# A change to a kernel

A Trainium2 kernel in raw Bass. Each change is traced through the code before it is run; then its result is given, and at the end why.

## The inputs

From the reference program:

~~~python
kernel_name = 'mk_gnn_preln_d4_gnn_r8_35d8ca'
~~~

The reference program's inputs, by name, type and shape:

~~~text
x: float32 [12500, 64]
src: int32 [212500]
dst: int32 [212500]
edge_attr_32: float32 [212500, 32]
L0_gnn_Wh: float32 [4, 64, 64]
L0_gnn_weight: float32 [256, 64]
L1_gnn_W: float32 [64, 128]
L1_gnn_b: float32 [64]
L2_gnn_W1: float32 [64, 128]
L2_gnn_as1: float32 [8, 16]
L2_gnn_ad1: float32 [8, 16]
L2_gnn_b1: float32 [128]
L2_gnn_W2: float32 [128, 128]
L2_gnn_as2: float32 [8, 16]
L2_gnn_ad2: float32 [8, 16]
L2_gnn_b2: float32 [128]
L2_gnn_W3: float32 [128, 64]
L2_gnn_as3: float32 [1, 64]
L2_gnn_ad3: float32 [1, 64]
L2_gnn_b3: float32 [64]
L2_gnn_Wp: float32 [64, 64]
L2_gnn_bp: float32 [64]
L3_gnn_u: float32 [64]
L3_gnn_W1a: float32 [96, 128]
L3_gnn_b1a: float32 [128]
L3_gnn_W1b: float32 [128, 128]
L3_gnn_b1b: float32 [128]
L3_gnn_W1c: float32 [128, 64]
L3_gnn_b1c: float32 [64]
L3_gnn_W2a: float32 [129, 128]
L3_gnn_b2a: float32 [128]
L3_gnn_W2b: float32 [128, 64]
L3_gnn_b2b: float32 [64]
~~~

## The kernel

This version passes the check below. Parts that the changes do not touch are left out, as marked.

~~~python
from contextlib import ExitStack
import numpy as np
import concourse.bass as bass
from concourse import mybir
F32 = mybir.dt.float32
BF16 = mybir.dt.bfloat16
I32 = mybir.dt.int32
ALU = mybir.AluOpType
ACT = mybir.ActivationFunctionType
AX = mybir.AxisListType
P = 128
N = 12500
E = 212500
D = 64
# ... lines 15 to 17 left out
GT = 16
# ... lines 19 to 30 left out
QT = 4
QUADS = GT // QT
BANK = 512
CHUNK = NT // 7
SPAN = 7
SPANS = NT // SPAN
VALUES = SPAN * HEADS
ROUND = 1.5 * 2 ** 23
NEUTRAL = EP + T
CHUNKS = [slice(t, t + CHUNK) for t in range(0, NT, CHUNK)]
G4 = range(4)
B2 = range(2)
# ... lines 43 to 46 left out
class Tally:
    def __init__(self, ph, name, per_turn=0, inc=1, ahead=0):
        self.sem, self.per_turn, self.inc, self.ahead = ph.sem(name), per_turn, inc, ahead
    def at(self, it, n):
        return it * (self.per_turn * self.inc) + (n * self.inc + self.ahead)
# ... lines 52 to 65 left out
    def ps(self, name, shape, dt=F32):
        return self.stack.enter_context(self.nc.psum_tensor(f"{self.name}_{name}", shape, dt))
# ... lines 68 to 94 left out
def scatter(e, table, index, rows, bound=None):
# ... lines 96 to 121 left out
def spans_of(ts):
    return slice(ts.start // SPAN, ts.stop // SPAN)
# ... lines 124 to 136 left out
class Kernel:
# ... lines 138 to 172 left out
        ph = Phase(self.nc, "const")
# ... lines 174 to 193 left out
        ph.run(gpsimd=gpsimd, vector=vector)
# ... lines 195 to 201 left out
        both = ph.ps("d_ps", [P, BANK])
        ps, off_ps = both[:, 0:P], both[:, P:P + 1]
# ... lines 204 to 258 left out
    def first_pass(self, table, out, last):
        ph = Phase(self.nc, "e0")
        U = len(G4) * QUADS
        source, out_v = by_group(self.pairs_d), by_group(out)
        ends_v = last.rearrange("a (g t) c -> g a t c", t=GT)
        rows = self.edge_rows
        key = [ph.sb(f"key{k}", [P, GT]) for k in G4]
        got = [ph.sb(f"got{k}", [P, GT, D]) for k in G4]
        equal = [ph.sb(f"equal{k}", [P, GT, P]) for k in B2]
# ... lines 268 to 288 left out
        pick = [[ph.sb(f"pick{end}_{odd}", [P, P]) for odd in B2] for end in B2]
# ... lines 290 to 345 left out
        def at(q):
            return q // QUADS, slice((q % QUADS) * QT, (q % QUADS + 1) * QT)
# ... lines 348 to 418 left out
        def gpsimd(e):
            for end in B2:
                for odd in B2:
                    e.memset(pick[end][odd][:, :], 0.0).then_inc(pick_zero, 1)
            e.wait_ge(pick_zero, 4)
            for end in B2:
                for odd in B2:
                    e.affine_select(out=pick[end][odd][:, :], in_=pick[end][odd][:, :], compare_op=ALU.not_equal, fill=1.0,
                                    base=2 * HI * end - odd, pattern=[[1, P]], channel_multiplier=-2).then_inc(picked, 1)
# ... lines 428 to 461 left out
        def dve_equal(e, it, q):
# ... lines 463 to 468 left out
            e.tensor_tensor(equal[k % 2][:, tiles, :], ps_key[q % 2][:, :, :], over(key[buf(k)][:, tiles], P),
# ... lines 470 to 558 left out
        def act_copy(e, it, q):
# ... lines 560 to 562 left out
            e.activation(outs[k % 2][:, tiles, :], ps_sum[q % 2][:, :, 0:D], ACT.Copy).then_inc(copied.sem, 1)
# ... lines 564 to 569 left out
        def act_halve(e, it, q):
# ... lines 571 to 573 left out
            e.activation(equal_b[k % 2][:, tiles, :], equal[k % 2][:, tiles, :], ACT.Copy).then_inc(halved.sem, 1)
# ... lines 575 to 610 left out
        def pe_nodes(e, it, q):
            if in_last_turn(it) and q == U - 1:
                e.wait_ge(picked, 4)
                e.wait_ge(halves_in, 1)
                for end in B2:
                    for odd in B2:
                        last_i = e.matmul(ps_nodes[:, end, :], pick[end][odd][:, :], halves[:, end * LO + odd * P:end * LO + (odd + 1) * P],
                                          start=odd == 0, stop=odd == 1)
# ... lines 619 to 623 left out
        def pe_sums(e, it, q):
# ... lines 625 to 628 left out
            for i in range(QT):
                t = tiles.start + i
                last_i = e.matmul(ps_sum[q % 2][:, i, 0:D], equal[k % 2][:, t, :], got[buf(k)][:, t, :], start=True, stop=True)
# ... lines 632 to 638 left out
        ph.run(sync=sync, gpsimd=gpsimd, vector=vector, scalar=scalar, tensor=tensor)
    def sort(self):
        ph = Phase(self.nc, "sort0")
# ... lines 642 to 661 left out
        U = 2 * GT
# ... lines 663 to 677 left out
        moved = [Tally(ph, f"moved{k}", 1, GT * 32, ahead=16) for k in B2]
# ... lines 679 to 682 left out
        def sync(e):
            count_sync(e)
            with e.Fori(0, IT) as it:
                for k in B2:
                    e.wait_ge(filled.sem, filled.at(it, k - 1))
                    e.wait_ge(moved[k].sem, moved[k].at(it, 0))
# ... lines 689 to 692 left out
        def vector(e):
# ... lines 694 to 698 left out
            def values(it, s):
                k, t = divmod(s, GT)
# ... lines 701 to 706 left out
            def place(it, k):
                e.wait_ge(look_read.sem, look_read.at(it, (k + 1) * GT))
                e.wait_ge(moved[k].sem, moved[k].at(it, 0))
# ... lines 710 to 718 left out
            with e.Fori(0, IT) as it:
                for k in B2:
# ... lines 721 to 727 left out
                    e.wait_ge(moved[k].sem, moved[k].at(it, 0))
# ... lines 729 to 740 left out
                                                   num[k][:, a, 0, t:t + 1], None, ALU.is_equal)
                        last.then_inc(hotted.sem, 1)
                        if s % GT:
                            values(it, s - 1)
                    values(it, k * GT + GT - 1)
                    place(it, k)
            e.sem_inc(look_read.sem, GT)
        def tensor(e):
            count_tensor(e)
            e.wait_ge(known, 1)
            e.sem_inc(looked.sem, looked.ahead)
            e.sem_inc(updated.sem, updated.ahead)
            e.matmul(ps_table[:, 0:P], self.ident[:, :], self.start_pos[:, 0, :], start=True, stop=True).then_inc(first, 1)
            def spread(it, s):
                k, t = divmod(s, GT)
                if t == 0:
                    e.wait_ge(split.sem, split.at(it, k + 1))
                e.wait_ge(bc_read.sem, bc_read.at(it, s - 1))
                e.wait_ge(bc_seen.sem, bc_seen.at(it, s - 1))
                e.transpose(ps_hi[s % 2][:, 0:P], num[k][:, 0, 0, t:t + 1].to_broadcast([P, P]), self.ident[:, :])
                e.transpose(ps_bc[s % 2][:, 0:P], num[k][:, 2, 0, t:t + 1].to_broadcast([P, P]), self.ident[:, :]).then_inc(bcast.sem, 1)
            with e.Fori(0, IT) as it:
                for s in range(U):
                    if s % GT == 0:
                        spread(it, s)
                    if (s + 1) % GT:
                        spread(it, s + 1)
                    e.wait_ge(tabled.sem, tabled.at(it, s))
                    e.wait_ge(hotted.sem, hotted.at(it, s + 1))
                    e.matmul(ps_table[:, 0:P], hot[s % 2][:, 0, :], hot[s % 2][:, 1, :], start=False, stop=True,
                             skip_group_check=True).then_inc(updated.sem, 1)
                    e.wait_ge(hotted_t.sem, hotted_t.at(it, s + 1))
                    e.wait_ge(look_read.sem, look_read.at(it, s - 1))
                    e.matmul(ps_look[s % 2][:, 0:P], hot_t[s % 2][:, :], table[s % 2][:, :], start=True, stop=True).then_inc(looked.sem, 1)
        def scalar(e):
            e.sem_inc(bc_seen.sem, bc_seen.ahead)
            e.sem_inc(hotted_t.sem, hotted_t.ahead)
            e.wait_ge(first, 1)
            e.activation(table[0][:, :], ps_table[:, 0:P], ACT.Copy).then_inc(table0, 1)
            e.wait_ge(table0, 1)
            e.sem_inc(tabled.sem, tabled.ahead)
            e.wait_ge(ready, 1)
            def distance(it, s):
                e.wait_ge(bcast.sem, bcast.at(it, s + 1))
                e.wait_ge(hotted_t.sem, hotted_t.at(it, s - 1))
                e.activation(dist[s % 2][:, :], ps_hi[s % 2][:, 0:P], ACT.Abs, scale=-1.0, bias=self.iota_part[:, :]).then_inc(bc_seen.sem, 1)
            def one_hot_t(it, s):
                e.wait_ge(bc_seen.sem, bc_seen.at(it, s + 1))
                e.wait_ge(looked.sem, looked.at(it, s - 1))
                e.activation(hot_t[s % 2][:, :], dist[s % 2][:, :], ACT.Relu, scale=-1.0, bias=one[:, :]).then_inc(hotted_t.sem, 1)
            with e.Fori(0, IT) as it:
                for s in range(U):
                    if s % GT == 0:
                        distance(it, s)
                        one_hot_t(it, s)
                    if (s + 1) % GT:
                        distance(it, s + 1)
                    e.wait_ge(updated.sem, updated.at(it, s + 1))
                    e.activation(table[(s + 1) % 2][:, :], ps_table[:, 0:P], ACT.Copy).then_inc(tabled.sem, 1)
                    if (s + 1) % GT:
                        one_hot_t(it, s + 1)
        def gpsimd(e):
            e.wait_ge(self.attr_copied, 16)
            for k in B2:
                e.dma_start(ph.prime(), self.ident[0:16, 0:1]).then_inc(moved[k].sem, 16)
            with e.Fori(0, IT) as it:
                for k in B2:
                    e.wait_ge(filled.sem, filled.at(it, k + 1))
                    e.wait_ge(placed.sem, placed.at(it, k + 1))
                    e.sem_inc(turns, 1)
                    for t in range(GT):
                        if t and t % QT == 0:
                            e.wait_ge(look_read.sem, look_read.at(it, (k + 1) * GT + t - 2 * QT))
                            e.sem_inc(turns, 1)
                        scatter(e, self.pairs_d, dest[k][:, t:t + 1], pair[k][:, t, :]).then_inc(moved[k].sem, 16)
                        scatter(e, self.attr_d, dest[k][:, t:t + 1], attr[k][:, t, :]).then_inc(moved[k].sem, 16)
            for k in B2:
                e.wait_ge(moved[k].sem, moved[k].at(0, IT))
        ph.run(sync=sync, vector=vector, tensor=tensor, scalar=scalar, gpsimd=gpsimd, when=self.unsorted)
    def sort_rows(self):
# ... lines 821 to 827 stand in the diff
        num = [ph.sb(f"num{k}", [P, 3, GT]) for k in G4]
        equal = [ph.sb(f"equal{k}", [P, GT, P], BF16) for k in G4]
        value = [ph.sb(f"value{k}", [P, GT, 3 * D], BF16) for k in G4]
        rows = [ph.sb(f"rows{k}", [P, GT, 1 + D]) for k in G4]
        hot_hi = [self.feat[:, k * QT:(k + 1) * QT, 0:D].bitcast(BF16) for k in G4]
        hot_lo = [ph.sb(f"hot_lo{k}", [P, QT, P], BF16) for k in G4]
        hot_t = [ph.sb(f"hot_t{k}", [P, QT, P]) for k in G4]
        table = [ph.sb(f"table{k}", [P, P]) for k in G4]
        before = ph.sb("before", [P, QT, P])
        junk = [self.feat[:, k * QT:(k + 1) * QT, 0:D].bitcast(BF16) for k in range(2 * n4, 3 * n4)]
        junk_l = [ph.sb(f"junk_l{k}", [P, P]) for k in G4]
        rank, base = ([ph.sb(f"{name}{k}", [P, GT]) for k in G4] for name in ("rank", "base"))
        pos, dest = ([ph.sb(f"{name}{k}", [P, GT], I32) for k in G4] for name in ("pos", "dest"))
        tmp = [ph.sb(f"tmp{k}", [P, 2, GT], I32) for k in B2]
        one = ph.sb("one", [P, 1])
        dist, dist_h = ([self.feat[:, k * QT:(k + 1) * QT, 0:D].bitcast(BF16) for k in (first, first + 1)] for first in (n4, n4 + 2))
# ... lines 844 to 850 stand in the diff
        split = Tally(ph, "split", n4, ahead=n4)
        bcast = Tally(ph, "bcast", U)
        bc_read = Tally(ph, "bc_read", U, ahead=2)
        bc_seen = Tally(ph, "bc_seen", U, ahead=2)
        hotted_t = Tally(ph, "hotted_t", U, ahead=2)
        dist_made = Tally(ph, "dist_made", U * QT)
        hotted_hi = Tally(ph, "hotted_hi", U)
        hotted_lo = Tally(ph, "hotted_lo", U)
        looked = Tally(ph, "looked", U, ahead=4)
# ... lines 860 to 867 stand in the diff
        first, table0, ready, turns, tail_moved = (ph.sem(k) for k in ("first", "table0", "ready", "turns", "tail_moved"))
        spread = SpreadStarts(self, ph, 1, self.own_rows, self.values1, "own")
        TG = P // GT
        BLOCKS = NG // TG
        block_raw = [ph.sb(f"block_raw{k}", [P, TG, GT, 2], I32) for k in B2]
        block_key = [ph.sb(f"block_key{k}", [P, TG, GT]) for k in B2]
        block_line = [ph.sb(f"block_line{k}", [P, P]) for k in B2]
        block_link = [ph.sb(f"block_link{k}", [P, P], BF16) for k in B2]
        ahead_i, ahead_f = ph.sb("ahead_i", [P, BLOCKS], I32), ph.sb("ahead_f", [P, BLOCKS])
        block_key_made, block_up, block_down, block_linked, ahead_in, ahead_set, ahead_made = (
            ph.sem(k) for k in ("block_key_made", "block_up", "block_down", "block_linked", "ahead_in", "ahead_set", "ahead_made"))
        block_in, block_out = ([ph.sem(f"{name}{k}") for k in B2] for name in ("block_in", "block_out"))
        def at(q):
            k, i = divmod(q, QUADS)
            return k, range(i * QT, (i + 1) * QT)
        def stepped(e, *parts):
            far = max(reach for reach, part in parts)
            def step(it, s, end=None):
                for reach, part in parts:
                    if s + reach >= 0 and (end is None or s + reach < end):
                        part(e, it, s + reach)
            for s in range(-far, 0):
                step(0, s)
            with e.Fori(0, TURNS - 1) as it:
                for s in range(U):
                    step(it, s)
            for s in range(U):
                step(TURNS - 1, s, U)
        def block_load(e, b):
            e.dma_start(block_raw[b % 2][:, :, :, :].rearrange("p g t c -> p g (t c)"),
                        source[b * TG:(b + 1) * TG, :, :, :].rearrange("g p t c -> p g (t c)")).then_inc(block_in[b % 2], 16)
        def block_store(e, b):
            e.wait_ge(block_linked, 2 * (b + 1))
            e.dma_start(self.links_d[b * P:(b + 1) * P, :], block_link[b % 2][:, :]).then_inc(block_out[b % 2], 16)
        def block_numbers(e, b):
            e.wait_ge(block_in[b % 2], 16 * (b // 2 + 1))
            if b >= 2:
                e.wait_ge(block_up, b - 1)
            e.tensor_copy(block_key[b % 2][:, :, :], block_raw[b % 2][:, :, :, 0]).then_inc(block_key_made, 1)
        def block_turn(e, b):
            e.wait_ge(block_key_made, b + 1)
            if b >= 2:
                e.wait_ge(block_down, b - 1)
            e.transpose(ps_look[b % 2][:, 0, :], block_key[b % 2][:, :, :].rearrange("p g t -> p (g t)"), self.ident[:, :]).then_inc(block_up, 1)
        def block_copy(e, b):
            e.wait_ge(block_up, b + 1)
            if b >= 2:
                e.wait_ge(block_linked, 2 * (b - 1))
            e.activation(block_line[b % 2][:, :], ps_look[b % 2][:, 0, :], ACT.Copy).then_inc(block_down, 1)
        def block_links(e, b):
            e.wait_ge(block_down, b + 1)
            if b >= 2:
                e.wait_ge(block_out[b % 2], 16 * (b // 2))
            to, of = block_link[b % 2], block_line[b % 2]
            e.tensor_tensor(to[:, 1:P], of[:, 1:P], of[:, 0:P - 1], ALU.is_equal).then_inc(block_linked, 1)
            e.tensor_tensor(to[:, 0:1], of[:, 0:1], ahead_f[:, b:b + 1], ALU.is_equal).then_inc(block_linked, 1)
        def sync(e):
            e.wait_ge(ahead_set, 1)
            last_keys = self.tile_keys[0, :]
            e.dma_start(ahead_i[1:P, 0:1], last_keys[0:P - 1].rearrange("(q b) -> q b", b=1)).then_inc(ahead_in, 16)
            e.dma_start(ahead_i[:, 1:BLOCKS], last_keys[P - 1:T - 1].rearrange("(b q) -> q b", q=P)).then_inc(ahead_in, 16)
            for b in B2:
                block_load(e, b)
            for b in range(BLOCKS):
                if b + 2 < BLOCKS:
                    e.wait_ge(block_key_made, b + 1)
                    block_load(e, b + 2)
                block_store(e, b)
            for b in range(BLOCKS - 2, BLOCKS):
                e.wait_ge(block_out[b % 2], 16 * (b // 2 + 1))
            with e.Fori(0, TURNS) as it:
                for k in G4:
# ... lines 940 to 946 stand in the diff
            b, of = k % n4, raw[k % n4][:, :, 1]
            e.wait_ge(loaded[b].sem, loaded[b].at(it, 1 + k // n4))
            e.tensor_scalar(part[k % 2][:, 0], of, 7, None, ALU.logical_shift_right).then_inc(ints.sem, 1)
            e.tensor_scalar(part[k % 2][:, 1], of, P - 1, None, ALU.bitwise_and).then_inc(ints.sem, 1)
            e.wait_ge(ints.sem, ints.at(it, 2 * k + 2))
            e.tensor_copy(num[b][:, 0:2], part[k % 2][:, :, :])
            e.tensor_copy(num[b][:, 2], of).then_inc(split.sem, 1)
        def next_numbered(e, it, q):
            if q % QUADS == 0:
                numbered(e, it, q // QUADS)
        def dve_hot(e, it, q):
            k, tiles = at(q)
            e.wait_ge(split.sem, split.at(it, k + 1))
            e.wait_ge(updated.sem, updated.at(it, q - 3))
            e.wait_ge(look_read.sem, look_read.at(it, q - 3))
            for t in tiles:
                last = e.tensor_scalar(hot_lo[q % 4][:, t % QT, :], self.iota_free[:, :], num[k % n4][:, 1, t:t + 1], None, ALU.is_equal)
            last.then_inc(hotted_lo.sem, 1)
        def dve_hot_t(e, it, q):
            e.wait_ge(bc_seen.sem, bc_seen.at(it, q + 1))
            e.wait_ge(looked.sem, looked.at(it, q - 3))
            e.tensor_scalar(hot_t[q % 4][:, :, :], dist[q % 2][:, :, :], P / 2, None, ALU.is_lt).then_inc(hotted_t.sem, 1)
        def dve_rank(e, it, q):
            k, tiles = at(q)
            e.wait_ge(bcast.sem, bcast.at(it, q + 1))
            e.wait_ge(bc_read.sem, bc_read.at(it, q))
            for t in tiles:
                n = t % QT + 1
                last = e.scalar_tensor_tensor(junk[n - 1][:, 0:n, :], ps_bc[q % 2][:, 0:n, :], num[k % n4][:, 2, t:t + 1],
                                              before[:, QT - n:QT, :], ALU.is_equal, ALU.mult, accum_out=rank[k % n4][:, t:t + 1])
            last.then_inc(bc_read.sem, 1)
        def dve_base(e, it, q):
            k, tiles = at(q)
            e.wait_ge(looked.sem, looked.at(it, q + 1))
            e.wait_ge(hotted_lo.sem, hotted_lo.at(it, q + 1))
            e.wait_ge(look_read.sem, look_read.at(it, q))
            for t in tiles:
                last = e.tensor_tensor_reduce(out=junk_l[t % QT][:, :], in0=ps_look[q % 2][:, t % QT, :], in1=hot_lo[q % 4][:, t % QT, :],
                                              scale=1.0, scalar=0.0, op0=ALU.mult, op1=ALU.add, accum_out=base[k][:, t:t + 1])
            last.then_inc(look_read.sem, 1)
            if q % QUADS == QUADS - 1:
                place(e, it, k)
        def place(e, it, k):
            d, p, (t0, t1) = dest[k][:, :], pos[k][:, :], (tmp[k % 2][:, 0], tmp[k % 2][:, 1])
            e.wait_ge(look_read.sem, look_read.at(it, (k + 1) * QUADS))
            e.wait_ge(moved[k].sem, moved[k].at(it, 0))
            e.tensor_tensor(p, base[k][:, :], rank[k][:, :], ALU.add).then_inc(numbers.sem, 1)
            e.tensor_copy(rows[k][:, :, 0], num[k][:, 2])
            e.wait_ge(numbers.sem, numbers.at(it, 5 * k + 1))
            e.tensor_scalar(d, p, 0x7FFFFFFF ^ (GROUP - 1), None, ALU.bitwise_and).then_inc(numbers.sem, 1)
            e.tensor_scalar(t0, p, P - 1, 4, ALU.bitwise_and, ALU.logical_shift_left).then_inc(numbers.sem, 1)
            e.tensor_scalar(t1, p, 7, GT - 1, ALU.logical_shift_right, ALU.bitwise_and).then_inc(numbers.sem, 1)
            e.wait_ge(numbers.sem, numbers.at(it, 5 * k + 4))
            e.tensor_tensor(d, d, t0, ALU.bitwise_or).then_inc(numbers.sem, 1)
            e.wait_ge(numbers.sem, numbers.at(it, 5 * k + 5))
            e.tensor_tensor(d, d, t1, ALU.bitwise_or).then_inc(placed.sem, 1)
        def vector(e):
            e.sem_inc(split.sem, split.ahead)
            e.sem_inc(bc_read.sem, bc_read.ahead)
            e.sem_inc(look_read.sem, look_read.ahead)
            e.memset(one[:, :], 1.0).then_inc(ready, 1)
            e.memset(before[:, 0:QT - 1, :], 1.0).then_inc(ready, 1)
            e.tensor_copy(before[:, QT - 1, :], self.below[:, :]).then_inc(ready, 1)
            e.tensor_scalar(middle[:, :], self.iota_part[:, :], -float(P), (1.0 - P) / 2, ALU.mult, ALU.add).then_inc(ready, 1)
            e.sem_inc(hotted_t.sem, hotted_t.ahead)
            e.wait_ge(ready, 4)
            e.memset(ahead_i[:, :], 0).then_inc(ahead_set, 1)
            e.wait_ge(ahead_in, 32)
            e.tensor_copy(ahead_f[:, :], ahead_i[:, :]).then_inc(ahead_made, 1)
            e.wait_ge(ahead_made, 1)
            for b in range(BLOCKS + 1):
                if b < BLOCKS:
                    block_numbers(e, b)
                if b:
                    block_links(e, b - 1)
            stepped(e, (4, next_numbered), (3, dve_hot), (2, dve_hot_t), (2, dve_rank), (0, dve_base))
            e.sem_inc(look_read.sem, QUADS)
        def pe_spread(e, it, q):
            k, tiles = at(q)
            e.wait_ge(split.sem, split.at(it, k + 1))
            e.wait_ge(bc_read.sem, bc_read.at(it, q - 1))
            e.wait_ge(bc_seen.sem, bc_seen.at(it, q - 1))
            for t in tiles:
                last = e.transpose(ps_bc[q % 2][:, t % QT, :], num[k % n4][:, 2, t:t + 1].to_broadcast([P, P]), self.ident[:, :])
            last.then_inc(bcast.sem, 1)
        def pe_update(e, it, q):
            e.wait_ge(tabled.sem, tabled.at(it, q))
            e.wait_ge(hotted_lo.sem, hotted_lo.at(it, q + 1))
            e.wait_ge(hotted_hi.sem, hotted_hi.at(it, q + 1))
            for i in range(QT):
                last = e.matmul(ps_table[:, 0:P], hot_hi[q % 4][:, i, :], hot_lo[q % 4][:, i, :], start=False, stop=True,
                                skip_group_check=True)
            last.then_inc(updated.sem, 1)
        def pe_look(e, it, q):
            e.wait_ge(tabled.sem, tabled.at(it, q))
            e.wait_ge(hotted_t.sem, hotted_t.at(it, q + 1))
            e.wait_ge(look_read.sem, look_read.at(it, q - 1))
            for i in range(QT):
# ... lines 1045 to 1061 stand in the diff
            e.sem_inc(fills.sem, fills.ahead)
            e.matmul(ps_table[:, 0:P], self.ident[:, :], self.start_pos[:, 1, :], start=True, stop=True).then_inc(first, 1)
            for b in range(BLOCKS):
                block_turn(e, b)
            e.wait_ge(block_down, BLOCKS)
            stepped(e, (3, pe_spread), (2, pe_update), (1, pe_look), (0, pe_carry))
        def act_hot(e, it, q):
            k, tiles = at(q)
            e.wait_ge(split.sem, split.at(it, k + 1))
            for t in tiles:
                e.activation(dist_h[q % 2][:, t % QT, :], self.iota_free[:, :], ACT.Abs, scale=-1.0,
                             bias=num[k % n4][:, 0, t:t + 1]).then_inc(dist_made.sem, 1)
            e.wait_ge(dist_made.sem, dist_made.at(it, (q + 1) * QT))
            e.wait_ge(updated.sem, updated.at(it, q - 3))
            e.activation(hot_hi[q % 4][:, :, :], dist_h[q % 2][:, :, :], ACT.Relu, scale=-1.0, bias=one[:, :]).then_inc(hotted_hi.sem, 1)
        def act_hot_t(e, it, q):
            e.wait_ge(bcast.sem, bcast.at(it, q + 1))
            e.wait_ge(hotted_t.sem, hotted_t.at(it, q - 1))
            e.activation(dist[q % 2][:, :, :], ps_bc[q % 2][:, :, :], ACT.Abs, bias=middle[:, :]).then_inc(bc_seen.sem, 1)
        def act_table(e, it, q):
            e.wait_ge(updated.sem, updated.at(it, q + 1))
# ... lines 1083 to 1095 stand in the diff
            e.wait_ge(first, 1)
            e.activation(table[0][:, :], ps_table[:, 0:P], ACT.Copy).then_inc(table0, 1)
            e.wait_ge(table0, 1)
            e.sem_inc(tabled.sem, tabled.ahead)
            e.wait_ge(ready, 4)
            for b in range(BLOCKS):
                block_copy(e, b)
            stepped(e, (3, act_hot), (3, act_hot_t), (2, act_table), (0, act_carry))
        def gpsimd(e):
            for k in G4:
                e.dma_start(ph.prime(), self.ident[0:16, 0:1]).then_inc(moved[k].sem, 16)
# ... lines 1107 to 1113 stand in the diff
                if tiles < GT:
                    e.dma_start(by_group(self.sorted_rows)[it * n4 + k, :, tiles:, :], rows[k][:, tiles:, :]).then_inc(tail_moved, 16)
            with e.Fori(0, TURNS - 1) as it:
                for k in G4:
                    group(it, k, GT)
            for k in G4:
                group(TURNS - 1, k, REAL[k])
            for k in G4:
                e.wait_ge(moved[k].sem, moved[k].at(0, TURNS) - 16 * (GT - REAL[k]))
            e.wait_ge(tail_moved, 16 * sum(tiles < GT for tiles in REAL))
            spread.end(e)
        ph.run(sync=sync, vector=vector, tensor=tensor, scalar=scalar, gpsimd=gpsimd)
        self.own_kept.stack.close()
    def carried_pass(self, values, out, last):
        ph = Phase(self.nc, "e1")
        tiles_in = TileValues(self, ph, 1, self.table_p3, values)
        keys = TileKeys(self, ph, 1, by_group(self.sorted_rows), F32)
        group_f = ph.sb("group_f", [NG, GT])
        group_in, group_known = ph.sem("group_in"), ph.sem("group_known")
        n4 = len(G4)
        U = n4 * QUADS
        CUTS = 8
        rows_v, values_v, out_v = by_group(self.sorted_rows), by_group(values), by_group(out)
        ends_v = last.rearrange("a (g t) c -> g a t c", t=GT)
        rows = [ph.sb(f"rows{k}", [P, GT, 1 + D]) for k in G4]
        value = [ph.sb(f"value{k}", [P, GT, 3 * D], BF16) for k in G4]
        equal = [ph.sb(f"equal{k}", [P, QT, P], BF16) for k in range(U)]
        cut = [ph.sb(f"cut{k}", [P, 3, QT, D], BF16) for k in range(CUTS)]
        rest = [ph.sb(f"rest{k}", [P, QT, D]) for k in G4]
        outs = [ph.sb(f"outs{k}", [P, GT, D]) for k in G4]
        ps_key = [ph.ps(f"ps_key{k}", [P, QT, P]) for k in G4]
        ps_fill = [ph.ps(f"ps_fill{k}", [P, QT, P]) for k in B2]
        ps_sum = [ph.ps(f"ps_sum{k}", [P, QT, P]) for k in B2]
        loaded = [Tally(ph, f"loaded{k}", 1, 32) for k in G4]
        stored = [Tally(ph, f"stored{k}", 1, 48, ahead=48) for k in G4]
        spread = Tally(ph, "spread", U)
        equaled = Tally(ph, "equaled", U, ahead=n4)
        fills = Tally(ph, "fills", U, ahead=U)
        added = Tally(ph, "added", U, ahead=2)
        cut_1 = Tally(ph, "cut_1", U, ahead=U)
        relued = Tally(ph, "relued", U // 2)
        less_even = Tally(ph, "less_even", U // 2, ahead=U // 2)
        less_odd = Tally(ph, "less_odd", U // 2)
        cut_2 = Tally(ph, "cut_2", U)
        cut_3 = Tally(ph, "cut_3", U, ahead=n4)
        summed = Tally(ph, "summed", U, ahead=U)
        copied = Tally(ph, "copied", U, ahead=2)
        def place(q):
            k, i = divmod(q, QUADS)
            return k % n4, slice(i * QT, (i + 1) * QT), k // n4
        def stepped(e, *parts):
            def step(it, s, end=None):
                for reach, part in parts:
                    if s + reach >= 0 and (end is None or s + reach < end):
                        part(it, s + reach)
            for s in range(-max(reach for reach, part in parts), 0):
                step(0, s)
            with e.Fori(0, TURNS - 1) as it:
                for s in range(U):
                    step(it, s)
            for s in range(U):
                step(TURNS - 1, s, U)
        def sync(e):
            e.dma_start(group_f[:, :], rows_v[:, 0, :, 0]).then_inc(group_in, 16)
            tiles_in.sync(e)
            def load(it, k):
                g = bass.ds(it * n4 + k, 1)
                e.wait_ge(fills.sem, fills.at(it, (k + 1) * QUADS - U))
                e.dma_start(value[k][:, :, :], values_v[g, :, :, :].rearrange("g p t c -> (g p) t c")).then_inc(loaded[k].sem, 16)
                e.wait_ge(less_even.sem, less_even.at(it, ((k + 1) * QUADS - U) // 2))
                e.wait_ge(cut_1.sem, cut_1.at(it, (k + 1) * QUADS - U))
                e.dma_start(rows[k][:, :, :], rows_v[g, :, :, :].rearrange("g p t c -> (g p) t c")).then_inc(loaded[k].sem, 16)
            def store(it, k):
                g = bass.ds(it * n4 + k, 1)
                e.wait_ge(copied.sem, copied.at(it, (k + 1) * QUADS))
                e.dma_start(out_v[g, :, :, :].rearrange("g p t c -> (g p) t c"), outs[k][:, :, :]).then_inc(stored[k].sem, 16)
                for a in B2:
                    e.dma_start(ends_v[g, a, :, :], outs[k][a * (P - 1):a * (P - 1) + 1, :, :]).then_inc(stored[k].sem, 16)
            for k in G4:
                load(0, k)
# ... lines 1194 to 1202 left out
        def tensor(e):
# ... lines 1204 to 1211 left out
            def spread_rows(it, q):
# ... lines 1213 to 1215 left out
                for i in range(QT):
                    for a in range(3):
                        last_i = e.matmul(ps_fill[q % 2][:, i, 0:D], equal[q % U][:, i, :], value[k][:, tiles.start + i, a * D:(a + 1) * D],
                                          start=a == 0, stop=a == 2)
                last_i.then_inc(fills.sem, 1)
            def sums(it, q):
                e.wait_ge(cut_3.sem, cut_3.at(it, q + 1))
                e.wait_ge(copied.sem, copied.at(it, q - 1))
                for i in range(QT):
                    for a in range(3):
                        last_i = e.matmul(ps_sum[q % 2][:, i, 0:D], equal[q % U][:, i, :], cut[q % CUTS][:, a, i, :],
                                          start=a == 0, stop=a == 2)
                last_i.then_inc(summed.sem, 1)
            e.sem_inc(fills.sem, fills.ahead)
            e.sem_inc(summed.sem, summed.ahead)
            stepped(e, (8, spread_keys), (6, spread_rows), (0, sums))
        def vector(e):
            def compare(it, q):
# ... lines 1234 to 1236 left out
                e.tensor_tensor(equal[q % U][:, :, :], ps_key[q % 4][:, :, :], over(rows[k][:, tiles, 0], P), ALU.is_equal).then_inc(equaled.sem, 1)
            def add(it, q):
                k, tiles, _ = place(q)
                e.wait_ge(fills.sem, fills.at(it, q + 1))
                e.tensor_tensor(rows[k][:, tiles, 1:], ps_fill[q % 2][:, :, 0:D], rows[k][:, tiles, 1:], ALU.add).then_inc(added.sem, 1)
# ... lines 1242 to 1255 left out
        def scalar(e):
# ... lines 1257 to 1264 left out
            def second_part(it, q):
                less = less_odd if q % 2 else less_even
                e.wait_ge(less.sem, less.at(it, q // 2 + 1))
                e.activation(cut[q % CUTS][:, 1], rest[q % 4][:, :, :], ACT.Copy).then_inc(cut_2.sem, 1)
            def copy_sums(it, q):
# ... lines 1270 to 1272 left out
                e.activation(outs[k][:, tiles, :], ps_sum[q % 2][:, :, 0:D], ACT.Copy).then_inc(copied.sem, 1)
# ... lines 1274 to 1291 left out
        ph.run(sync=sync, tensor=tensor, vector=vector, scalar=scalar, gpsimd=gpsimd)
    def gat_pass(self, name, table, out, last, values, heads, ch):
        ph = Phase(self.nc, name)
        n4 = len(G4)
        U = n4 * QUADS
# ... lines 1297 to 1301 left out
        H = slice(0, heads)
        ends_v = last[:, N4:].rearrange("a (g t) c -> g a t c", t=GT)
        rows = self.edge_rows
        got = [ph.sb(f"got{k}", [P, GT, FG]) for k in G4]
        equal = [ph.sb(f"equal{k}", [P, QT, P]) for k in G4]
# ... lines 1307 to 1319 left out
        value = [held[:, k * GT * VALUES:(k + 1) * GT * VALUES].rearrange("p (a n) -> p a n", n=SPAN) for k in G4]
# ... lines 1321 to 1358 left out
        carried = Tally(ph, "carried", 3)
# ... lines 1360 to 1376 left out
        brought = [Tally(ph, f"brought{k}", 1, 16) for k in G4]
# ... lines 1378 to 1402 left out
        def at(q):
            return q // QUADS, slice((q % QUADS) * QT, (q % QUADS + 1) * QT)
# ... lines 1405 to 1408 left out
        def sync(e):
            def bring_value(g, k):
                e.dma_start(value[k].rearrange("p (t h) n -> p t (h n)", t=GT), values_v[g, :, :, :].rearrange("g p t c -> (g p) t c")).then_inc(loaded[k].sem, 16)
            def bring_equal(g, k):
                e.dma_start(equal_b[k][:, :, :], equal_v[g, :, :, :].rearrange("g p t c -> (g p) t c")).then_inc(brought[k].sem, 16)
# ... lines 1414 to 1473 left out
        def pe_sum(e, it, q):
# ... lines 1475 to 1478 left out
            for i in range(QT):
                t = tiles.start + i
                last_i = e.matmul(ps_sum[q % 2][:, i, 0:FG], equal[q % 4][:, i, :], got[k][:, t, :], start=True, stop=True)
# ... lines 1482 to 1488 left out
        def act_copy(e, it, q):
# ... lines 1490 to 1492 left out
            e.activation(outs[k % 2][:, tiles, 0:FG], ps_sum[q % 2][:, :, 0:FG], ACT.Copy).then_inc(copied.sem, 1)
# ... lines 1494 to 1507 left out
        def values_up(e, it, new, some):
            n = 2 * new + (some is late)
            e.wait_ge(filled.sem, filled.at(it, n))
            for i in some:
                last_i = e.transpose(ps_value[0:W, i - some[0], :], scores_of(value[buf(new)][:, :, i]), self.ident[:, :])
# ... lines 1513 to 1597 left out
        def act_equal(e, it, q):
            k, tiles = at(q)
            e.wait_ge(brought[buf(k)].sem, brought[buf(k)].at(it, 1 + k // n4))
            e.wait_ge(summed.sem, summed.at(it, q - 3))
            e.activation(equal[q % 4][:, :, :], equal_b[buf(k)][:, tiles, :], ACT.Copy).then_inc(equaled.sem, 1)
        def act_stage(e, it, new, mid, old):
# ... lines 1604 to 1608 left out
            if new is not None:
                e.wait_ge(key_up.sem, key_up.at(it, new + 1))
                e.wait_ge(masked.sem, masked.at(it, new - 1))
                e.activation(key_t[new % 2][0:W, :], up[new % 2][0:W, 0, :], ACT.Copy).then_inc(key_down.sem, 1)
            copy_and_equal(0)
            copy_and_equal(1)
            if mid is not None:
# ... lines 1616 to 1619 left out
                e.activation(got[buf(mid)][:, :, HF:FG], by_tile(up[mid % 2][:, 3, 0:W]), ACT.Copy).then_inc(weighed.sem, 1)
                free_out(e, it, mid)
                e.activation(outs[mid % 2][:, :, FG:FO], by_tile(up[mid % 2][:, 0, 0:W]), ACT.Copy).then_inc(m_kept.sem, 1)
            copy_and_equal(2)
            copy_and_equal(3)
        def pe_ends(e, it, b):
# ... lines 1626 to 1632 left out
            for slot, cols, f in ((0, slice(HF + heads, FO), heads), (1, slice(HF, HF + heads), heads), (2, slice(0, HF), HF)):
# ... lines 1634 to 1648 left out
        def act_ends(e, it):
            e.wait_ge(ends_up.sem, ends_up.at(it, 1))
            e.wait_ge(acc_summed.sem, acc_summed.at(it, 0))
            e.activation(m_t[:, :], fin_a[H, 0, 0:N4], ACT.Copy).then_inc(ends_down.sem, 1)
            e.activation(s_t[:, :], fin_a[H, 1, 0:N4], ACT.Copy).then_inc(ends_down.sem, 1)
            e.activation(acc_t[0:HF, :], fin_a[0:HF, 2, 0:N4], ACT.Copy).then_inc(ends_down.sem, 1)
# ... lines 1655 to 1660 left out
        def dve_maxima(e, it, b):
# ... lines 1662 to 1666 left out
            for r in (m_run[:, :], s_run[:, :], acc_run[0:HF, :]):
                e.tensor_copy(r[:, 0:1], r[:, N4:N4 + 1]).then_inc(carried.sem, 1)
            e.tensor_scalar(neg[:, :], chain[b][H, :], -1.0, BIG, ALU.add, ALU.mult).then_inc(negated.sem, 1)
            e.wait_ge(carried.sem, carried.at(it, 3))
# ... lines 1671 to 1795 left out
        ph.run(sync=sync, gpsimd=gpsimd, tensor=tensor, vector=vector, scalar=scalar)
    def attr_pass(self, name, table, out, weights, own_weights):
        ph = Phase(self.nc, name)
        n4, H, K = len(G4), 2 * D, D + DE
        U = n4 * QUADS
# ... lines 1801 to 1804 left out
        own_quads = [slice(t, min(t + QT, NT)) for t in range(0, NT, QT)]
# ... lines 1806 to 1810 left out
        rows = self.edge_rows
# ... lines 1812 to 1835 left out
        def at(q):
            k, i = divmod(q, QUADS)
            return k, slice(i * QT, (i + 1) * QT)
# ... lines 1839 to 1889 left out
        def act_own(e, b):
# ... lines 1891 to 1894 left out
            e.activation(h_t[b % 4][0:K2, 0:n, :], ps_first[b % 2][0:K2, 0:n, :], ACT.Copy).then_inc(own_down, 1)
# ... lines 1896 to 1934 left out
        def set_attrs(e, it, k):
            e.wait_ge(attrs_in[k % n4].sem, attrs_in[k % n4].at(it, 1 + k // n4))
            e.wait_ge(turned.sem, turned.at(it, (k + 1) * QUADS - U))
            e.activation(got[k % n4][:, :, D:K], attrs[k % n4][:, :, :], ACT.Copy).then_inc(attrs_set.sem, 1)
        def act_next_attrs(e, it, q):
            k, i = divmod(q, QUADS)
# ... lines 1941 to 1949 left out
        def act_copy(e, it, q):
# ... lines 1951 to 1953 left out
            e.activation(outs[k % 2][:, tiles, :], ps_back[q % 2][:, :, :], ACT.Copy).then_inc(copied.sem, 1)
# ... lines 1955 to 2014 left out
        ph.run(sync=sync, gpsimd=gpsimd, tensor=tensor, vector=vector, scalar=scalar)
    def finish_sums(self, name, s, out, last, FO, heads=0):
        HF = FO - 2 * heads
        ph = Phase(self.nc, name)
        rows = ph.sb("rows", [P, TB, FO])
# ... lines 2020 to 2022 left out
        ps = [ph.ps(f"ps{k}", [P, QT, P]) for k in range(8)]
# ... lines 2024 to 2028 left out
        if heads:
            H = slice(0, heads)
# ... lines 2031 to 2041 left out
            ins = [(m_t, slice(HF + heads, FO), heads), (s_t, slice(HF, HF + heads), heads), (acc_t, slice(0, HF), HF)]
        else:
            ins = [(acc_t, slice(0, FO), FO)]
# ... lines 2045 to 2096 left out
        def scalar(e):
            n = 0
            for to, cols, f in ins:
                for b0, m in quads:
                    n += 1
                    e.wait_ge(turned, n)
                    e.activation(to[0:f, b0 * P:(b0 + m) * P], ps[(n - 1) % NQ][0:f, 0:m, :].rearrange("p a b -> p (a b)"), ACT.Copy).then_inc(kept, 1)
            if heads:
# ... lines 2105 to 2109 left out
                e.activation(rows[:, :, HF + heads:FO], small[0], ACT.Copy).then_inc(m_in, 1)
                merge.scalar(e)
                e.wait_ge(s_up, 1)
                e.activation(rows[:, :, HF:HF + heads], small[1], ACT.Copy).then_inc(s_in, 1)
            for b0, m in quads:
                n += 1
                e.wait_ge(turned, n)
                e.activation(rows[:, b0:b0 + m, 0:F], ps[b0 // QT][:, 0:m, 0:F], ACT.Copy).then_inc(kept, 1)
# ... lines 2118 to 2162 left out
        ph.run(sync=sync, gpsimd=gpsimd if heads else None, tensor=tensor, vector=vector, scalar=scalar)
    def block0(self):
# ... lines 2165 to 2169 left out
        def upper_lower(a):
            return slice(a * D, (a + 1) * D)
        def every_second(t0, a, m):
            return slice(t0 + a, t0 + a + 2 * m - 1, 2)
        turned_h = Phase(self.nc, "b0t")
        h_t = turned_h.sb("h_t", [P, PAIRS, P])
        ph = Phase(self.nc, "b0a")
# ... lines 2177 to 2193 left out
        def turn(j, v):
            first = CHUNKS[j].start // 2 + QT * v
            return 2 * j + v, slice(first, min(first + QT, CHUNKS[j].stop // 2))
# ... lines 2197 to 2256 left out
        def scores(e, n):
            g, a = divmod(n, 2)
            j, d = divmod(g, DUALS)
# ... lines 2260 to 2270 left out
        def vector(e):
            e.wait_ge(x_in[0], 16)
            norm.vector(e, 0)
            for j in range(n_chunks):
                if j + 1 < n_chunks:
                    e.wait_ge(x_in[j + 1], 16)
                    norm.centre(e, j + 1)
                    products(e, j, slice(0, 3))
                    norm.variance(e, j + 1)
                    products(e, j, slice(3, 6))
                    norm.scale(e, j + 1)
                    products(e, j, slice(6, None))
                else:
                    in_order(e)
                    products(e, j, slice(0, None))
# ... lines 2286 to 2289 left out
        def scalar(e):
            def keep(j, v):
                u, pairs = turn(j, v)
                e.wait_ge(turned, u + 1)
                e.activation(h_t[:, pairs, :], ps_t[u % 2][:, 0:pairs.stop - pairs.start, :], ACT.Copy).then_inc(kept, 1)
# ... lines 2295 to 2302 left out
        ph.run(sync=sync, gpsimd=gpsimd, tensor=tensor, vector=vector, scalar=scalar)
        ph = Phase(self.nc, "b0b")
# ... lines 2305 to 2374 left out
        ph.run(sync=sync, gpsimd=gpsimd, tensor=tensor, vector=vector, scalar=scalar)
# ... lines 2376 to 2378 left out
        last = self.dram("last0", (2, T, D))
# ... lines 2380 to 2387 left out
        ph = Phase(self.nc, "b0c")
# ... lines 2389 to 2470 left out
        ph.run(sync=sync, gpsimd=gpsimd, tensor=tensor, vector=vector, scalar=scalar)
# ... lines 2472 to 2475 left out
        out, last = self.sums[1], self.dram("last1", (2, T, D))
# ... lines 2477 to 2479 left out
        ph = Phase(self.nc, "b1c")
# ... lines 2481 to 2520 left out
        ph.run(sync=sync, gpsimd=gpsimd, tensor=tensor, vector=vector, scalar=scalar)
# ... lines 2522 to 2525 left out
        out, last = self.shares[n - 1], self.dram(f"gat_last{n}", (2, len(G4) * GT + T, FO))
        self.gat_pass(f"eg{n}", table, out, last, self.values2, heads, ch)
        return out
    def gat_next(self, n, heads, ch, tables, out, next_heads, next_ch, after=None):
# ... lines 2530 to 2532 left out
        ph = Phase(self.nc, f"g{n}c")
# ... lines 2534 to 2568 left out
        ph.run(sync=sync, gpsimd=gpsimd, tensor=tensor, vector=vector, scalar=scalar)
# ... lines 2570 to 2574 left out
        for n, heads, ch, after in ((1, HEADS, CH, None), (2, 1, D, ins["L2_gnn_Wp"])):
# ... lines 2576 to 2590 left out
        ph = Phase(self.nc, "g3c")
# ... lines 2592 to 2658 left out
        ph.run(sync=sync, gpsimd=close.collect.gpsimd, tensor=tensor, vector=vector, scalar=scalar)
        out = self.sums[2]
        self.attr_pass("e3", table, out, (w_first, bias_a, w_mid, bias_b), (w_own, w_right, w_left, w_c_t, w_join, bias_e))
        ph = Phase(self.nc, "b3c")
# ... lines 2663 to 2689 left out
        ph.run(sync=sync, gpsimd=collect.gpsimd, tensor=tensor, vector=vector, scalar=scalar)
        kept.stack.close()
class Linear:
    def __init__(self, kn, ph, src, weight, cols, steps, ready=None):
# ... lines 2694 to 2699 left out
        self.batches = [slice(t, min(t + self.B, NT)) for t in range(0, NT, self.B)]
# ... lines 2701 to 2720 left out
    def scalar(self, e):
        for b, ts in enumerate(self.batches):
# ... lines 2723 to 2726 left out
            e.activation(self.src_t[b % 2][0:self.K, 0:n, :], self.ps_t[b % 2][0:self.K, 0:n, :], ACT.Copy).then_inc(self.kept, 1)
# ... lines 2728 to 2737 left out
class ChunkLinear:
    def __init__(self, kn, ph, name, src, weight, cols, steps, ready, bufs=(2, 2), keep=None, keep_as=ACT.Copy):
# ... lines 2740 to 2749 left out
    def batches(self, j):
        for i in range(self.per):
            t = CHUNKS[j].start + i * self.B
            yield j * self.per + i, slice(t, min(t + self.B, CHUNKS[j].stop))
# ... lines 2754 to 2777 left out
    def scalar(self, e, j, some=slice(0, None)):
# ... lines 2779 to 2793 left out
    def scalar_through(self, e, j, evacuate, some=slice(0, None)):
# ... lines 2795 to 2799 left out
        for i in list(range(len(todo) + 1))[some]:
            if i < len(todo):
                self.scalar(e, j, slice(i, i + 1))
# ... lines 2803 to 2807 left out
    def __init__(self, kn, ph, h=None):
# ... lines 2809 to 2929 left out
    def __init__(self, kn, ph, heads, ch, table, own, out, bias_row, ring=2):
# ... lines 2931 to 3001 left out
    def __init__(self, kn, ph, to, s, out, rows=None):
# ... lines 3003 to 3012 left out
    def __init__(self, kn, ph, s, rows, values, name="rows"):
        self.rows, self.values, self.start_row = rows, values, kn.start_row[:, s, :]
# ... lines 3015 to 3024 left out
        self.rows, self.values, self.group_row = rows, values, kn.group_row
# ... lines 3026 to 3058 left out
    def __init__(self, kn, ph, s, table, values, keys=None):
# ... lines 3060 to 3072 left out
        self.by_tile, self.last = ph.sb("key_by_tile", [NG, GT], dt), ph.sb("key_last", [P, T], dt)
# ... lines 3074 to 3090 left out
class GatOpen:
    def __init__(self, kn, ph, n, heads, ch, K, hid, ready, ring=None, after=None):
        self.kn, self.ins, self.n, self.heads, self.HF, self.K, self.hid, self.ring, self.after = kn, kn.ins, n, heads, heads * ch, K, hid, ring, after
# ... lines 3094 to 3106 left out
        self.tiles = TileValues(kn, ph, 0, self.own, kn.values2, keys=kn.group_of_tile)
# ... lines 3108 to 3156 left out
    def scalar(self, e, j):
# ... lines 3158 to 3166 left out
        def project(e, b, ts, k, ps):
            at = slice(ts.start - CHUNKS[j].start, ts.stop - CHUNKS[j].start)
            e.activation(self.hid(j)[:, at, :], ps[:, :, 0:FG], ACT.Copy).then_inc(out, 1)
            e.activation(dst_rows[:, at, :], ps[:, :, FG:FO], ACT.Copy).then_inc(out, 1)
        self.lin.scalar_through(e, j, project)
        self.lin.done(e, j)
        e.activation(self.dst[:, spans_of(CHUNKS[j]), 0:heads, :], by_span(dst_rows[:, :, :]).rearrange("p g n h -> p g h n"), ACT.Copy).then_inc(self.regrouped, 1)
# ... lines 3174 to 3218 left out
~~~

## The check

Each version is built for the chip and then run in the instruction-level simulator with its race detector on. The run must end, and the outputs must be finite and agree with the reference within bounds. A version can fail by a data race, a semaphore race, a deadlock, NaN or inf, wrong values, a read of memory that it has not written, or a refusal by the build. The simulator fills memory that was never written with NaN and refuses most reads of bytes that still belong to an earlier tile.

## Change 1, to the kernel above

~~~diff
--- before.py
+++ after.py
@@ -821,7 +821,6 @@
         ph = Phase(self.nc, "sort1")
         n4 = len(G4)
         U = n4 * QUADS
-        OCT = GT // 2
         source, equal_v, values_v = by_group(self.pairs_d), by_group(self.equal_d), by_group(self.values_q)
         raw = [ph.sb(f"raw{k}", [P, GT, 2], I32) for k in G4]
         part = [ph.sb(f"part{k}", [P, 2, GT], I32) for k in B2]
@@ -844,7 +843,7 @@
         middle = ph.sb("middle", [P, 1])
         ps_bc, ps_look = ([ph.ps(f"{name}{k}", [P, QT, P]) for k in B2] for name in ("ps_bc", "ps_look"))
         ps_table = ph.ps("ps_table", [P, BANK])
-        ps_fill = ph.ps("ps_fill", [P, OCT, D])
+        ps_fill = ph.ps("ps_fill", [P, 2, QT, D])
         loaded = [Tally(ph, f"loaded{k}", 1, 16) for k in G4]
         brought = [Tally(ph, f"brought{k}", 1, 32) for k in G4]
         ints = Tally(ph, "ints", 2 * n4)
@@ -860,8 +859,8 @@
         look_read = Tally(ph, "look_read", U, ahead=4)
         updated = Tally(ph, "updated", U, ahead=4)
         tabled = Tally(ph, "tabled", U, ahead=1)
-        fills = Tally(ph, "fills", 2 * n4, ahead=2 * n4)
-        carried = Tally(ph, "carried", 2 * n4, ahead=1)
+        fills = Tally(ph, "fills", U, ahead=U)
+        carried = Tally(ph, "carried", U, ahead=2)
         numbers = Tally(ph, "numbers", 5 * n4)
         placed = Tally(ph, "placed", n4)
         moved = [Tally(ph, f"moved{k}", 1, GT * 16, ahead=16) for k in G4]
@@ -940,7 +939,7 @@
                     g = bass.ds(it * n4 + k, 1)
                     e.wait_ge(split.sem, split.at(it, k + 1 - n4))
                     e.dma_start(raw[k][:, :, :], source[g, :, :, :].rearrange("g p t c -> (g p) t c")).then_inc(loaded[k].sem, 16)
-                    e.wait_ge(fills.sem, fills.at(it, (k + 1 - n4) * 2))
+                    e.wait_ge(fills.sem, fills.at(it, (k + 1 - n4) * QUADS))
                     e.dma_start(equal[k][:, :, :], equal_v[g, :, :, :].rearrange("g p t c -> (g p) t c")).then_inc(brought[k].sem, 16)
                     e.dma_start(value[k][:, :, :], values_v[g, :, :, :].rearrange("g p t c -> (g p) t c")).then_inc(brought[k].sem, 16)
         def numbered(e, it, k):
@@ -1045,17 +1044,14 @@
                 last = e.matmul(ps_look[q % 2][:, i, :], hot_t[q % 4][:, i, :], table[q % 4][:, :], start=True, stop=True)
             last.then_inc(looked.sem, 1)
         def pe_carry(e, it, q):
-            o, odd = divmod(q, 2)
-            if odd:
-                k = o // 2
-                e.wait_ge(brought[k].sem, brought[k].at(it, 1))
-                e.wait_ge(carried.sem, carried.at(it, o))
-                for i in range(OCT):
-                    t = (o % 2) * OCT + i
-                    for a in range(3):
-                        last = e.matmul(ps_fill[:, i, :], equal[k][:, t, :], value[k][:, t, a * D:(a + 1) * D],
-                                        start=a == 0, stop=a == 2)
-                last.then_inc(fills.sem, 1)
+            k, tiles = at(q)
+            e.wait_ge(brought[k].sem, brought[k].at(it, 1))
+            e.wait_ge(carried.sem, carried.at(it, q - 1))
+            for t in tiles:
+                for a in range(3):
+                    last = e.matmul(ps_fill[:, q % 2, t % QT, :], equal[k][:, t, :], value[k][:, t, a * D:(a + 1) * D],
+                                    start=a == 0, stop=a == 2)
+            last.then_inc(fills.sem, 1)
         def tensor(e):
             e.sem_inc(looked.sem, looked.ahead)
             e.sem_inc(updated.sem, updated.ahead)
@@ -1083,13 +1079,11 @@
             e.wait_ge(looked.sem, looked.at(it, q - 2))
             e.activation(table[(q + 1) % 4][:, :], ps_table[:, 0:P], ACT.Copy).then_inc(tabled.sem, 1)
         def act_carry(e, it, q):
-            o, odd = divmod(q, 2)
-            if odd:
-                k, i = divmod(o, 2)
-                e.wait_ge(fills.sem, fills.at(it, o + 1))
-                if i == 0:
-                    e.wait_ge(moved[k].sem, moved[k].at(it, 0))
-                e.activation(rows[k][:, i * OCT:(i + 1) * OCT, 1:], ps_fill[:, :, :], ACT.Copy).then_inc(carried.sem, 1)
+            k, tiles = at(q)
+            e.wait_ge(fills.sem, fills.at(it, q + 1))
+            if q % QUADS == 0:
+                e.wait_ge(moved[k].sem, moved[k].at(it, 0))
+            e.activation(rows[k][:, slice(tiles.start, tiles.stop), 1:], ps_fill[:, q % 2, :, :], ACT.Copy).then_inc(carried.sem, 1)
         def scalar(e):
             e.sem_inc(bc_seen.sem, bc_seen.ahead)
             e.sem_inc(carried.sem, carried.ahead)
@@ -1107,7 +1101,7 @@
             spread.gpsimd(e, lambda e, j: None)
             def group(it, k, tiles):
                 e.wait_ge(placed.sem, placed.at(it, k + 1))
-                e.wait_ge(carried.sem, carried.at(it, (k + 1) * 2))
+                e.wait_ge(carried.sem, carried.at(it, (k + 1) * QUADS))
                 e.sem_inc(turns, 1)
                 for t in range(tiles):
                     scatter(e, self.sorted_rows, dest[k][:, t:t + 1], rows[k][:, t, :]).then_inc(moved[k].sem, 16)
~~~

### Trace

**1. The diff, hunk by hunk.**
- `OCT` is removed from `sort_rows`.
- `ps_fill` goes from `[P, OCT, D]` to `[P, 2, QT, D]`, still a single PSUM tensor.
- `fills` becomes `U` per turn with `ahead=U`. `carried` becomes `U` per turn with `ahead=2`, where it was 1.
- `sync`: the wait before the `equal[k]` and `value[k]` loads becomes `fills.at(it, (k + 1 - n4) * QUADS)`.
- `pe_carry`: runs at each q, with 4 tiles into `ps_fill[:, q % 2, ...]`, waiting on `carried.at(it, q - 1)`.
- `act_carry`: runs at each q, copying `ps_fill[:, q % 2]` into four tiles of `rows[k]`.
- `gpsimd` `group`: waits on `carried.at(it, (k + 1) * QUADS)`.

**2. Constants and shapes.** `GT = 16`, `QT = 4` and `QUADS = 4`. `G4` gives `n4 = 4`, so `U = 16`. The old `ps_fill` held 8 * 64 * 4 = 2048 bytes per partition. The new one holds 2 * 4 * 64 * 4 = 2048 bytes, so the bank count is unchanged. Each half is 1024 bytes and the pair fills exactly one 2 KiB bank. The matmul output `ps_fill[:, q % 2, t % QT, :]` is `[P, 64]` fp32. The copy reads `[P, 4, 64]` and writes `rows[k][:, 4i:4i+4, 1:]`, which is also `[P, 4, 64]`. Operands are legal: PE writes PSUM, and ACT reads PSUM and writes SBUF.

**3. `fills` arithmetic.** `e.sem_inc(fills.sem, fills.ahead)` now seeds 16.
- `act_carry` q=0, turn 0 waits for 17, which is met by the first `pe_carry`. At q=15 it waits for 32. In turn 1 at q=0 it waits for 33.
- `sync` at turn 0, k=0 waits for 0 + (1 - 4) * 4 + 16 = 4, already met by the seed. At k=3 it waits for 16, also met.
- In turn 1, k=0 waits for 16 + 4 = 20, that is, 4 real increments. Quads 0..3 of group 0 have then consumed `equal[0]` and `value[0]`. In the last turn the same form holds with 16 more per turn.

No buffer is overwritten early here, since matmuls complete in program order on TensorE and the increment sits on the last one.

**4. `carried` arithmetic.** The scalar engine seeds 2.
- `pe_carry` q=0, turn 0 waits for 0 - 1 + 2 = 1, met by the seed. At q=1 it waits for 2, also met by the seed. At q=2 it waits for 3, so `act_carry(0)` is complete.
- At q=15 it waits for 16, meaning 14 real increments, so `act_carry(13)` is complete. In turn 1 at q=0 it waits for 17, meaning 15 increments, so quad 14 of turn 0 is complete.
- `group` k=0 waits for 4 + 2 = 6, four real copies. At k=3 it waits for 18, all sixteen.

The scatter therefore never sees a partial row. For byte reuse the ring is right: quad q overwrites the half that quad q-2 used.

**5. `rows` reuse.** Could a copy at q=4k+1 overwrite rows that are still being scattered? `act_carry` waits on `moved[k]` at `q % QUADS == 0`, and ACT runs its instructions as a strict FIFO, so quads 1..3 follow that wait. `place` on DVE writes only column 0 of `rows[k]`, other bytes. This closes.

**6. Deadlock.** In each step PE runs spread(s+3), update(s+2), look(s+1), carry(s). ACT runs hot(s+3), hot_t(s+3), table(s+2), carry(s). `pe_carry(q)` needs `act_carry(q-2)`, two steps back. `act_carry(q)` needs `pe_carry(q)`, the last item of PE's step q. PE's step q+1 needs `tabled` up to `act_table(q+2)`, which ACT issues in step q before `act_carry(q)`, and that copy needs only `pe_update(q+2)`, earlier in PE's step q. `brought` is now needed one step earlier, but its load depends only on the previous turn. No cycle appears.

**7. Accumulation bits.** Each `start=a == 0` clears the written bits of the whole bank, including the half not being written. Does that break a sum? Every group of three matmuls finishes before the next begins on PE, and the data of finished tiles stays. So the sums stay correct in value.

**8. Two engines in one bank.** The halves share a bank, so can PE write half 1 while ACT reads half 0? Take q=0 and q=1. `act_carry(0)` starts once `fills` reaches 17. `pe_carry(1)` waits for `carried` at 2, which is the seed alone, so it does not wait for that copy. In the middle, `pe_carry(9)` waits for 10, that is 8 copies, through `act_carry(7)`; `act_carry(8)` may still be reading.

Does another wait in PE's step q+1 order it after `act_carry(q)`?
- `pe_spread(q+4)` waits on `bc_seen` through `act_hot_t(q+2)`, an ACT instruction of step q-1.
- `pe_update(q+3)` waits for `act_table(q+2)` and `act_hot(q+3)`, both issued in step q before `act_carry(q)`.
- `pe_look(q+2)` waits for `dve_hot_t(q+2)` and `dve_base(q)`. `dve_base` waits on `looked`, `hotted_lo` and `look_read`, none of which are raised by `act_carry`.

None of these follows `act_carry(q)`. A PE write and an ACT read on the same bank and all four quadrants are therefore unordered. The Trainium skill's PSUM page states that TensorE writing while ScalarE reads one bank × quadrant at the same time raises `PSUM_COLLISION`, disjoint columns included, and that hardware does not arbitrate.

**9. How it stood before.** With `carried` at `ahead=1`, `pe_carry` octet o waited for o real copies, so the previous copy had finished. That wait was what kept PE and ACT apart in this bank. `ahead=2` removes it. Elsewhere, two-deep rings such as `ps_bc` and `ps_look` use separate tensors of `[P, QT, P]`, 2048 bytes each, one bank per slot. `ps_bc` is read by ACT and DVE without mutual order in code that passes, so a read against a read is evidently tolerated; here one side is a write.

**10. Weighing.** Counts, shapes, reuse and sums hold. The fault left is the unordered TensorE write against the ScalarE read in the one `ps_fill` bank, present from q=1 on. The forecast is a PSUM bank conflict reported as a data race. The main doubt is whether disjoint halves are judged by bytes instead of by bank.

Verdict before the run: it fails with a data race (chance of passing: 22 in 100).

### Result

The version failed with a data race.

~~~text
PsumBankConflict: PSUM bank conflict (core 0): PE WRITE(sort1_ps_fill) and the earlier Activation READ(sort1_ps_fill) both use PSUM bank 5, partitions 0-31, and nothing orders them: the earlier instruction is Activation instruction #3463 and engine PE is only synchronized with Activation instructions through #3462.
Prior Instruction I-9450 : ACT Activation wait:S[sort1_moved0]>=R[Activation_tmp_9447] out=[dt.float32@sort1_rows0_set+1:[[1040, 128], [65, 4], [1, 64]]] in=[dt.float32@sort1_ps_fill_set:[[512, 128], [1, 256]], 0, 1, 0] func=ActivationFunctionType.Copy  update:S[sort1_carried]++1
Current Instruction I-10178 :  PE Matmult wait:S[sort1_carried]>=R[PE_tmp_10122] out=[dt.float32@sort1_ps_fill_set+256:[[512, 128], [1, 64]]] in=[dt.bfloat16@sort1_value0_set+768:[[3072, 128], [1, 64]], dt.bfloat16@sort1_equal0_set+512:[[2048, 128], [1, 128]]] start_tensor_calc=True stop_tensor_calc=False tile_size=(128, 128) tile_position=(0, 0) 
~~~

## Trying a fix

Step 8 found it: I-9450 is the Activation read of half 0 (#3463), I-10178 is `pe_carry(1)` writing at +256 in bank 5, and PE is ordered only through #3462. The halves need separate banks; restoring `ahead=1` would also order them but would undo the two-deep ring.

~~~diff
--- before.py
+++ after.py
@@ -844,5 +844,5 @@
         ps_bc, ps_look = ([ph.ps(f"{name}{k}", [P, QT, P]) for k in B2] for name in ("ps_bc", "ps_look"))
         ps_table = ph.ps("ps_table", [P, BANK])
-        ps_fill = ph.ps("ps_fill", [P, 2, QT, D])
+        ps_fill = [ph.ps(f"ps_fill{k}", [P, QT, P]) for k in B2]
         loaded = [Tally(ph, f"loaded{k}", 1, 16) for k in G4]
         brought = [Tally(ph, f"brought{k}", 1, 32) for k in G4]
@@ -1050,5 +1050,5 @@
             for t in tiles:
                 for a in range(3):
-                    last = e.matmul(ps_fill[:, q % 2, t % QT, :], equal[k][:, t, :], value[k][:, t, a * D:(a + 1) * D],
+                    last = e.matmul(ps_fill[q % 2][:, t % QT, 0:D], equal[k][:, t, :], value[k][:, t, a * D:(a + 1) * D],
                                     start=a == 0, stop=a == 2)
             last.then_inc(fills.sem, 1)
@@ -1084,5 +1084,5 @@
             if q % QUADS == 0:
                 e.wait_ge(moved[k].sem, moved[k].at(it, 0))
-            e.activation(rows[k][:, slice(tiles.start, tiles.stop), 1:], ps_fill[:, q % 2, :, :], ACT.Copy).then_inc(carried.sem, 1)
+            e.activation(rows[k][:, slice(tiles.start, tiles.stop), 1:], ps_fill[q % 2][:, :, 0:D], ACT.Copy).then_inc(carried.sem, 1)
         def scalar(e):
             e.sem_inc(bc_seen.sem, bc_seen.ahead)
~~~

Each slot is 4 * 128 * 4 = 2048 bytes, one whole bank, and `carried.at(it, q - 1)` already orders `pe_carry(q)` after `act_carry(q - 2)`, the last reader of its slot. The printed tensors now take 2 + 2 + 1 + 2 = 7 of 8 banks. The risk is PSUM taken by the left-out `SpreadStarts` body, which is unlikely, or a later fault hidden so far. A pass is expected. Chance of passing: 92 in 100.

The patched version passed the check.

The pass confirms that one bank per parity, with the `ahead=2` wait unchanged, removes the conflict, and that no further fault shows in the simulator; the patched version was not run on a chip. It cures the fault and adds no order: PE may still fill one slot while ScalarE reads the other. It gives up one more PSUM bank, seven in the printed tensors. That `SpreadStarts` leaves enough PSUM was a guess at left-out lines; the pass bears it out. The remark before the patch that restoring `ahead=1` would also order the two is false. `scalar` seeds `carried.ahead`, so `carried.at(it, q - 1)` demands q - 1 real copies whatever `ahead` is; the wait that would order them is `carried.at(it, q)`.

## Why change 1 failed

The rule comes from the Trainium skill's PSUM page and the message: no two engines may touch one PSUM bank and quadrant unless something orders them. Before the change, `carried.at(it, o)` demanded o real copies beyond the seed, so the single bank was never read and written together. After it, `carried.at(it, q - 1)` demands only q - 1, which leaves out `act_carry(q - 1)`.

A chip would be harmed whenever the two overlap: the page gives `PSUM_COLLISION` and wrong read data even at disjoint columns. No run on a chip is shown.

The trace in hindsight. The forecast was right. Step 8 decided it, naming the very pair q=0 and q=1; its wait counts recount correctly.

Step 9 has a false clause: "`ps_bc` is read by ACT and DVE without mutual order". `dve_hot_t(q)` waits for `bc_seen.at(it, q + 1)`, that is q + 1 real increments, so `act_hot_t(q)` is done, and `dve_rank(q)` follows it on DVE's FIFO queue. The reads are ordered, so nothing there shows that read against read is tolerated; the Trainium skill counts such reads as collisions. The verdict did not rest on it. The same step's "`ahead=2` removes it" is false too: the seed grows with `ahead` and cancels it, and the order was lost because `pe_carry(q)` asks for `carried.at(it, q - 1)`, one copy fewer than `carried.at(it, q)`.

Step 6 also says too much with "needs only `pe_update(q+2)`": `act_table` waits for `looked.at(it, q - 2)` too, which for `act_table(q+2)` means `pe_look(q-1)`. PE issues that in step q-2, so the finding of no cycle stands, and the patched version, whose waits are the same, ran to the end.

The doubt in step 10, bytes or bank, is settled: the checker judges by bank and partitions. No second fault was named, and none showed.

To carry over. When a copy-out's semaphore is given more slack so that PE may fill one half of a PSUM buffer while ScalarE reads the other, check that the halves lie in different 2 KiB banks or in different 32-partition quadrants; disjoint columns of one bank and quadrant still conflict.
